# Graph-attention kernel in raw Bass: ordering of same-engine scratch writes on the Pool and Vector queues

A Trainium2 kernel in raw Bass, reviewed for correctness before it was run.

## The reference

~~~python
import numpy as np
import jax
import jax.numpy as jnp
def _softmax(x, axis=-1):
    return jax.nn.softmax(x, axis=axis)
def _gelu(x):
    return jax.nn.gelu(x, approximate=True)
def _silu(x):
    return jax.nn.silu(x)
def _sigmoid(x):
    return jax.nn.sigmoid(x)
def _layernorm(x, axis=-1, eps=1e-05):
    m = jnp.mean(x, axis=axis, keepdims=True)
    v = jnp.var(x, axis=axis, keepdims=True)
    return (x - m) / jnp.sqrt(v + eps)
def _scatter_add(tgt, idx, src, axis=0):
    return tgt.at[idx].add(src)
def _segment_sum(src, seg, n):
    return jax.ops.segment_sum(src, seg, n)
kernel_name = 'mk_adj_preln_d1_adj_r2_fe6a57'
def setup_inputs(seed: int=0):
    np.random.seed(seed)
    _w = jnp.asarray
    def _rec_inputs():
        import jax
        import jax.numpy as jnp
        _gk = jax.random.key(seed)
        x = -1.003e-05 + 0.01 * jax.random.normal(jax.random.fold_in(_gk, 1), (8192, 128), jnp.float32)
        _w = (1.0 + jnp.arange(8192, dtype=jnp.float32)) ** (-0.5)
        _w = _w / _w.mean()
        _pij = jnp.clip(0.00195312 * _w[:, None] * _w[None, :], 0.0, 1.0)
        _a = jax.random.uniform(jax.random.fold_in(_gk, 2), (8192, 8192)) < _pij
        adj = _a.astype(jnp.int32)
        return (x, adj)
    x, adj = _rec_inputs()
    def _L0_gnn_setup():
        import jax, jax.numpy as jnp
        import numpy as np
        EPS = 1e-07
        MAX_NORM = 1.0 - 0.001
        ALPHA = 0.2
        NEG_INF = -9000000000000000.0
        def _proj(x, max_norm=MAX_NORM):
            norm = jnp.clip(jnp.linalg.norm(x, axis=-1, keepdims=True), EPS)
            return jnp.where(norm > max_norm, x / norm * max_norm, x)
        def _logmap0(x):
            norm = jnp.clip(jnp.linalg.norm(x, axis=-1, keepdims=True), EPS, 1.0 - EPS)
            return jnp.arctanh(norm) * x / norm
        def _expmap0(v):
            norm = jnp.clip(jnp.linalg.norm(v, axis=-1, keepdims=True), EPS)
            return jnp.tanh(norm) * v / norm
        key = jax.random.key(seed)
        k1, k2, k3 = jax.random.split(key, 3)
        N, D = (6144, 128)
        x = jax.random.normal(k1, (N, D), dtype=jnp.float32) * 0.01
        adj = jax.random.randint(k2, (N, N), 0, 2, dtype=jnp.int32)
        a = jax.random.normal(k3, (2 * D, 1), dtype=jnp.float32) * 0.2
        a = _proj(a, 0.9)
        return {'x': x, 'adj': adj, 'a': a}
    _L0_gnn_all = _L0_gnn_setup()
    _L0_gnn_in = {k: v for k, v in _L0_gnn_all.items() if k in ('a',)}
    del _L0_gnn_all
    return {'x': x, 'adj': adj, 'L0_gnn_a': _L0_gnn_in['a']}
def reference(x, adj, L0_gnn_a):
    import jax
    import jax.numpy as jnp
    def _L0_gnn_ref(x, adj, a):
        import jax, jax.numpy as jnp
        import numpy as np
        EPS = 1e-07
        MAX_NORM = 1.0 - 0.001
        ALPHA = 0.2
        NEG_INF = -9000000000000000.0
        def _proj(x, max_norm=MAX_NORM):
            norm = jnp.clip(jnp.linalg.norm(x, axis=-1, keepdims=True), EPS)
            return jnp.where(norm > max_norm, x / norm * max_norm, x)
        def _logmap0(x):
            norm = jnp.clip(jnp.linalg.norm(x, axis=-1, keepdims=True), EPS, 1.0 - EPS)
            return jnp.arctanh(norm) * x / norm
        def _expmap0(v):
            norm = jnp.clip(jnp.linalg.norm(v, axis=-1, keepdims=True), EPS)
            return jnp.tanh(norm) * v / norm
        D = a.shape[0] // 2
        x_tan = _logmap0(x)
        wh1 = x_tan @ a[:D]
        wh2 = x_tan @ a[D:]
        e = jax.nn.leaky_relu(wh1 + wh2.T, ALPHA)
        scores = jnp.where(adj > 0, e, NEG_INF)
        attention = jax.nn.softmax(scores, axis=1)
        x_tan_prime = attention @ x_tan
        return _proj(_expmap0(x_tan_prime))
    h = jnp.maximum(_layernorm(x, axis=-1), 0.0)
    x = x + _L0_gnn_ref(h, adj, L0_gnn_a)
    return x
_drawn_inputs = setup_inputs
def setup_inputs(seed=0):
    import zlib
    import numpy as np
    out = dict(_drawn_inputs(seed))
    spreads = {}
    factors = {}
    for name, (base, spread) in spreads.items():
        noise = np.random.default_rng([zlib.crc32(name.encode()), seed]).standard_normal(out[name].shape)
        drawn = base * np.exp(spread * noise) if base else spread * noise
        out[name] = jnp.asarray(drawn.astype(out[name].dtype))
    for name, factor in factors.items():
        out[name] = (out[name] * factor).astype(out[name].dtype)
    return out
~~~

## The kernel before

This version failed with a data race:

~~~text
RaceCondition: Single-core race (core 0)
WRITE(carrier) without proper synchronization with prior op WRITE(carrier) which is Pool instruction #16, but this WRITE is only synchronized with Pool instructions through #11.
Prior Instruction I-425 :  PL TensorTensor wait:S[adj_in0]>=16 out=[dt.float32@carrier_set:[[1, 128], [1, 1]]] in=[dt.float32@half_set:[[2, 128], [1, 1]], dt.float32@half_set+1:[[2, 128], [1, 1]]] op=AluOpType.add 
Current Instruction I-428 :  PL TensorTensor wait:S[adj_in1]>=16 out=[dt.float32@carrier_set:[[1, 128], [1, 1]]] in=[dt.float32@half_set:[[2, 128], [1, 1]], dt.float32@half_set+1:[[2, 128], [1, 1]]] op=AluOpType.add 
~~~

~~~python
from contextlib import ExitStack
import concourse.bass as bass
from concourse import mybir
from concourse.bass import ds
ALU = mybir.AluOpType
ACT = mybir.ActivationFunctionType
AX_X = mybir.AxisListType.X
F32 = mybir.dt.float32
BF16 = mybir.dt.bfloat16
I32 = mybir.dt.int32
RMAX = bass.bass_isa.ReduceOp.max
P = 128
def gat_kernel(nc: bass.Bass, x: bass.AP, adj: bass.AP, att: bass.AP, out: bass.AP,
               a8_dram: bass.AP, brow_dram: bass.AP):
    N, D = x.shape
    NT = N // P
    R = 4
    BLK = R * P
    NB = N // BLK
    QW = 2048
    NQ = N // QW
    SQ = QW // P
    ST = N // P
    RING = NQ + 1
    DV = D + 1
    SLOPE = 0.2
    UP = 1.0 - SLOPE
    LN_EPS = 1e-5
    EPS = 1e-7
    NMAX = 1.0 - 2.0 ** -23
    MAX_NORM = 1.0 - 0.001
    BSC = 2.0 ** -24
    MARGIN = 60.0
    CH = 16
    NCH = NT // CH
    POS = [SQ * q + R * r for q in range(NQ - 1) for r in range(R)] + [ST - 16 + 3 * r for r in range(R)]
    LEAD = 3
    STATS_AT = ST - 4
    assert NB * BLK == N and D == P and ST % 4 == 0
    with ExitStack() as ctx:
        def sb(name, shape, dt=F32):
            return ctx.enter_context(nc.sbuf_tensor(name, shape, dt))
        def psum(name, shape, dt=F32):
            return ctx.enter_context(nc.psum_tensor(name, shape, dt))
        def sem(name):
            return ctx.enter_context(nc.semaphore(name))
        adj_sb = sb("adj_sb", [P, R, QW], I32)
        s_ring = sb("s_ring", [P, RING * R * QW], BF16)
        v = sb("v", [P, NT, DV])
        brow = sb("brow", [P, N], BF16)
        junk = sb("junk", [P, QW], BF16)
        a8row = sb("a8row", [P, 2 * BLK])
        t_sb = sb("t_sb", [P, 2, BLK])
        p_sb = sb("p_sb", [P, 4, BLK])
        diag = sb("diag", [P, 2 * BLK], BF16)
        fdiag = sb("fdiag", [P, BLK])
        musum = sb("musum", [P, DV])
        ident = sb("ident", [P, P])
        identb = sb("identb", [P, P], BF16)
        ones = sb("ones", [P, P])
        half = sb("half", [P, 2])
        avec = sb("avec", [P, 2])
        bns = sb("bns", [P, NT, 6])
        st = sb("st", [P, 16, NT])
        a8 = sb("a8", [P, NT])
        nb8 = sb("nb8", [P, NT])
        bias = sb("bias", [P, NT])
        mx = sb("mx", [P, 4])
        mxg = sb("mxg", [P, 4])
        glob = sb("glob", [P, 4])
        tr_a = sb("tr_a", [NT, P])
        tr_b = sb("tr_b", [NT, P], BF16)
        pm = sb("pm", [P, R, NQ])
        rs = sb("rs", [P, 6, R])
        acc_sb = sb("acc_sb", [P, R, DV])
        xb = sb("xb", [P, R, D])
        ob = sb("ob", [P, R, D])
        carrier = sb("carrier", [P, 1])
        vb = sb("vb", [P, R, D])
        fs = sb("fs", [P, 12, R])
        sq = sb("sq", [P, D])
        h_t = s_ring[:, 0:2 * N].bitcast(F32)
        h_sq = adj_sb[:, 0, 0:CH * D].bitcast(F32)
        mb = [psum(f"mb{i}", [P, 512]) for i in range(4)]
        acc = psum("acc", [P, 4 * 512])
        ab_ps = acc[:, 0:2 * NT].rearrange("p (t k) -> p t k", k=2)
        mu_ps = acc[:, 512:512 + DV]
        tr_ps = acc[:, 1024:1024 + 2 * P]
        x_in = [sem(f"x_in{i}") for i in range(NCH)]
        a_in = sem("a_in")
        adj_in = [sem(f"adj_in{r}") for r in range(R)]
        consts = sem("consts")
        v_ones = sem("v_ones")
        stats_ok = sem("stats_ok")
        rstd_ok = sem("rstd_ok")
        sqrt_ok = sem("sqrt_ok")
        h_ok = sem("h_ok")
        norm_ok = sem("norm_ok")
        ht_ps = sem("ht_ps")
        ht_sb = sem("ht_sb")
        ab_ok = sem("ab_ok")
        log_in = sem("log_in")
        log_ok = sem("log_ok")
        fac_ok = sem("fac_ok")
        v_ok = sem("v_ok")
        mu_ok = sem("mu_ok")
        mx_ok = sem("mx_ok")
        mxg_ok = sem("mxg_ok")
        rows_in = sem("rows_in")
        rows_ps = sem("rows_ps")
        rows_sb = sem("rows_sb")
        rows_out = sem("rows_out")
        brow_in = sem("brow_in")
        a8_in = sem("a8_in")
        dve_c = sem("dve_c")
        pool_c = sem("pool_c")
        act_c = sem("act_c")
        adj_clean = sem("adj_clean")
        signs = sem("signs")
        rowmax = sem("rowmax")
        diag_ok = sem("diag_ok")
        flag_used = sem("flag_used")
        masked = sem("masked")
        t_ok = sem("t_ok")
        exp_ok = sem("exp_ok")
        pv_ok = sem("pv_ok")
        acc_out = sem("acc_out")
        rden_ok = sem("rden_ok")
        vb_ok = sem("vb_ok")
        ss_ok = sem("ss_ok")
        root_in = sem("root_in")
        root_ok = sem("root_ok")
        tanh_in = sem("tanh_in")
        tanh_ok = sem("tanh_ok")
        gain_ok = sem("gain_ok")
        xb_in = sem("xb_in")
        ob_ok = sem("ob_ok")
        out_ok = sem("out_ok")
        x_view = x.rearrange("(t p) d -> p t d", p=P)
        block = ctx.enter_context(nc.Block())
        def vd(t):
            return v[:, t, 0:D]
        @block.sync
        def _(sp):
            for c in range(NCH):
                sp.dma_start(v[:, c * CH:(c + 1) * CH, 0:D],
                             x_view[:, c * CH:(c + 1) * CH, :]).then_inc(x_in[c], 16)
            for k in range(2):
                sp.dma_start(avec[:, k:k + 1], att[k * P:(k + 1) * P, :]).then_inc(a_in, 16)
            def load_item(b, q, r, wait):
                if wait is not None:
                    sp.wait_ge(signs, wait)
                    sp.wait_ge(rowmax, wait)
                sp.dma_start(adj_sb[:, r, :], adj[ds(b * BLK + r * P, P), q * QW:(q + 1) * QW]
                             ).then_inc(adj_in[r], 16)
            sp.wait_ge(norm_ok, 1)
            for r in range(R):
                load_item(0, 0, r, None)
            sp.wait_ge(rows_sb, 2)
            sp.dma_start(a8_dram.rearrange("(t p) -> t p", p=P), tr_a[:, :]).then_inc(rows_out, 16)
            sp.dma_start(brow_dram.rearrange("(t p) -> t p", p=P), tr_b[:, :]).then_inc(rows_out, 16)
            sp.wait_ge(rows_out, 32)
            sp.dma_start(brow[:, :], brow_dram.partition_broadcast(P)).then_inc(brow_in, 16)
            sp.dma_start(a8row[:, 0:BLK], a8_dram[0:BLK].partition_broadcast(P)).then_inc(a8_in, 16)
            for q in range(1, NQ):
                for r in range(R):
                    load_item(0, q, r, R * q + r - R + 1)
            def items(b):
                sp.wait_ge(t_ok, (b - 1) * ST)
                sp.dma_start(a8row[:, ds(b % 2 * BLK, BLK)],
                             a8_dram[ds(b * BLK, BLK)].partition_broadcast(P)).then_inc(a8_in, 16)
                for q in range(NQ):
                    for r in range(R):
                        load_item(b, q, r, b * (R * NQ) + (R * q + r - R + 1))
            def rows(t, b):
                return t[ds(b * BLK, BLK), :].rearrange("(r p) d -> p r d", p=P)
            def load_x(b):
                sp.dma_start(xb[:, :, :], rows(x, b)).then_inc(xb_in, 16)
            def store(b):
                sp.wait_ge(ob_ok, b + 1)
                sp.dma_start(rows(out, b), ob[:, :, :]).then_inc(out_ok, 16)
            items(1)
            load_x(0)
            items(2)
            with sp.Fori(3, NB) as b:
                store(b - 3)
                load_x(b - 2)
                items(b)
            for b in range(NB - 3, NB):
                store(b)
                if b + 1 < NB:
                    load_x(b + 1)
            sp.wait_ge(out_ok, 16 * NB)
        @block.gpsimd
        def _(pool):
            nc.gpsimd.memset(ident[:, :], 0.0).then_inc(pool_c, 1)
            nc.gpsimd.memset(ones[:, :], 1.0)
            nc.gpsimd.memset(half[:, 0:1], 0.5)
            nc.gpsimd.memset(half[:, 1:2], -0.5)
            pool.wait_ge(pool_c, 1)
            nc.gpsimd.affine_select(out=ident[:, :], in_=ident[:, :], compare_op=ALU.not_equal, fill=1.0,
                                    base=0, pattern=[[-1, P]], channel_multiplier=1).then_inc(pool_c, 1)
            pool.wait_ge(pool_c, 2)
            nc.gpsimd.tensor_copy(identb[:, :], ident[:, :]).then_inc(consts, 1)
            nc.gpsimd.memset(v[:, :, D:DV], 1.0).then_inc(v_ones, 1)
            pool.wait_ge(mx_ok, 1)
            nc.gpsimd.partition_all_reduce(mxg[:, 0:3], mx[:, 0:3], P, RMAX).then_inc(mxg_ok, 1)
            def pool_wait(semaphore, count):
                pool.wait_ge(semaphore, count)
                nc.gpsimd.tensor_tensor(carrier[:, :], half[:, 0:1], half[:, 1:2], ALU.add)
            def clean(r, turn):
                pool_wait(adj_in[r], turn)
                nc.gpsimd.tensor_scalar(adj_sb[:, r, :], adj_sb[:, r, :], 1.0, 0.0, ALU.min, ALU.max
                                        ).then_inc(adj_clean, 1)
            for q in range(NQ):
                for r in range(R):
                    clean(r, 16 * (q + 1))
            def weighted(done):
                pool_wait(rden_ok, done)
                for r in range(R):
                    last = nc.gpsimd.tensor_scalar(vb[:, r, :], acc_sb[:, r, 0:D], fs[:, 0, r:r + 1], None,
                                                   ALU.mult)
                last.then_inc(vb_ok, 1)
            def finish(done):
                pool_wait(gain_ok, done)
                pool_wait(out_ok, 16 * (done - 1))
                for r in range(R):
                    nc.gpsimd.tensor_scalar(ob[:, r, :], vb[:, r, :], fs[:, 10, r:r + 1], None, ALU.mult
                                            ).then_inc(pool_c, 1)
                pool.wait_ge(pool_c, 2 + R * done)
                pool.wait_ge(xb_in, 16 * done)
                nc.gpsimd.tensor_tensor(ob[:, :, :], ob[:, :, :], xb[:, :, :], ALU.add).then_inc(ob_ok, 1)
            for q in range(NQ):
                for r in range(R):
                    clean(r, 16 * (NQ + q + 1))
            with pool.Fori(1, NB - 1) as b:
                for q in range(NQ):
                    for r in range(R):
                        clean(r, (b + 1) * (16 * NQ) + 16 * (q + 1))
                    if q == 0:
                        weighted(b)
                finish(b)
            for b in (NB - 1, NB):
                weighted(b)
                finish(b)
        @block.scalar
        def _(act):
            act.wait_ge(stats_ok, 1)
            nc.scalar.activation(st[:, 4, :], st[:, 3, :], ACT.Sqrt).then_inc(sqrt_ok, 1)
            act.wait_ge(rstd_ok, 1)
            for t in range(NT):
                nc.scalar.activation(vd(t), vd(t), ACT.Relu, bias=st[:, 6, t:t + 1],
                                     scale=st[:, 5, t:t + 1]).then_inc(h_ok, 1)
            for g in range(NT // 4):
                act.wait_ge(ht_ps, g + 1)
                nc.scalar.activation(h_t[:, g * 512:(g + 1) * 512], mb[g % 4][:, :], ACT.Copy
                                     ).then_inc(ht_sb, 1)
            act.wait_ge(norm_ok, 1)
            nc.scalar.activation(st[:, 8, :], st[:, 7, :], ACT.Sqrt).then_inc(sqrt_ok, 1)
            act.wait_ge(log_in, 1)
            nc.scalar.activation(st[:, 11, :], st[:, 10, :], ACT.Ln).then_inc(log_ok, 1)
            act.wait_ge(rows_ps, 1)
            nc.scalar.activation(tr_a[:, :], tr_ps[0:NT, 0:P], ACT.Copy).then_inc(rows_sb, 1)
            nc.scalar.activation(tr_b[:, :], tr_ps[0:NT, P:2 * P], ACT.Copy).then_inc(rows_sb, 1)
            def sign(b, q, r):
                act.wait_ge(adj_clean, b * (R * NQ) + (R * q + r + 1))
                if not isinstance(b, int):
                    act.wait_ge(masked, (b - 1) * ST + SQ * q)
                slot = (b * NQ + q) % RING
                nc.scalar.activation(s_ring[:, ds(slot * (R * QW) + r * QW, QW)], adj_sb[:, r, :], ACT.Sign,
                                     bias=half[:, 1:2]).then_inc(signs, 1)
            def exp_step(b, j):
                act.wait_ge(t_ok, b * ST + (j + 1))
                if j >= 4 or not (isinstance(b, int) and b == 0):
                    act.wait_ge(pv_ok, b * ST + (j - 3))
                nc.scalar.activation(p_sb[:, j % 4, :], t_sb[:, j % 2, :], ACT.Exp, bias=bias[:, j:j + 1]
                                     ).then_inc(exp_ok, 1)
            def save_acc(b):
                act.wait_ge(pv_ok, b * ST + ST)
                act.wait_ge(vb_ok, b)
                a = acc[:, ds(b % 2 * 1024, 1024)].rearrange("p (k w) -> p k w", w=512)[:, :, 0:2 * DV]
                for k in range(2):
                    nc.scalar.activation(acc_sb[:, 2 * k:2 * k + 2, :], a[:, k, :].rearrange(
                        "p (r d) -> p r d", d=DV), ACT.Copy).then_inc(acc_out, 1)
            def squares(done):
                act.wait_ge(vb_ok, done)
                for r in range(R):
                    nc.scalar.activation(sq[:, :], vb[:, r, :], ACT.Square, accum_out=fs[:, 1, r:r + 1]
                                         ).then_inc(act_c, 1)
                    act.wait_ge(act_c, done * R - R + r + 1)
                nc.scalar.activation(fs[:, 3, :], fs[:, 1, :], ACT.Sqrt).then_inc(ss_ok, 1)
            def tanh(done):
                act.wait_ge(tanh_in, done)
                nc.scalar.activation(fs[:, 7, :], fs[:, 6, :], ACT.Tanh).then_inc(tanh_ok, 1)
            def act_block(b, items, finish):
                for j in range(ST):
                    if items and j in POS:
                        n = POS.index(j)
                        sign(b + 1, n // R, n % R)
                    if finish and j == 3:
                        save_acc(b - 1)
                    if finish and j == 18:
                        squares(b)
                    if finish and j == 42:
                        tanh(b)
                    exp_step(b, j)
            for q in range(NQ):
                for r in range(R):
                    sign(0, q, r)
            act_block(0, True, False)
            with act.Fori(1, NB - 1) as b:
                act_block(b, True, True)
            act_block(NB - 1, False, True)
            save_acc(NB - 1)
            squares(NB)
            tanh(NB)
        @block.vector
        def _(dve):
            links = [0]
            def link(ins):
                links[0] += 1
                ins.then_inc(dve_c, 1)
                dve.wait_ge(dve_c, links[0])
            V = nc.vector
            for t in range(NT):
                if t % CH == 0:
                    dve.wait_ge(x_in[t // CH], 16)
                last = V.bn_stats(bns[:, t, :], vd(t))
            link(last)
            link(V.tensor_tensor(st[:, 0, :], bns[:, :, 1], bns[:, :, 4], ALU.add))
            link(V.tensor_tensor(st[:, 1, :], bns[:, :, 1], bns[:, :, 4], ALU.subtract))
            link(V.tensor_tensor(st[:, 2, :], bns[:, :, 2], bns[:, :, 5], ALU.add))
            link(V.tensor_tensor(st[:, 1, :], st[:, 1, :], st[:, 1, :], ALU.mult))
            link(V.tensor_scalar(st[:, 2, :], st[:, 2, :], 1.0 / D, LN_EPS, ALU.mult, ALU.add))
            V.scalar_tensor_tensor(st[:, 3, :], st[:, 1, :], 0.25, st[:, 2, :], ALU.mult, ALU.add
                                   ).then_inc(stats_ok, 1)
            dve.wait_ge(sqrt_ok, 1)
            link(V.reciprocal(st[:, 5, :], st[:, 4, :]))
            V.scalar_tensor_tensor(st[:, 6, :], st[:, 0, :], -0.5, st[:, 5, :], ALU.mult, ALU.mult
                                   ).then_inc(rstd_ok, 1)
            for c in range(NCH):
                dve.wait_ge(h_ok, (c + 1) * CH)
                hc = v[:, c * CH:(c + 1) * CH, 0:D]
                hs = h_sq.rearrange("p (t d) -> p t d", d=D)
                link(V.tensor_tensor(hs, hc, hc, ALU.mult))
                link(V.tensor_reduce(st[:, 7, c * CH:(c + 1) * CH], hs, AX_X, ALU.add))
            V.tensor_copy(st[:, 0, :], st[:, 7, :]).then_inc(norm_ok, 1)
            dve.wait_ge(sqrt_ok, 2)
            link(V.tensor_scalar(st[:, 8, :], st[:, 8, :], EPS, NMAX, ALU.max, ALU.min))
            link(V.tensor_scalar(st[:, 9, :], st[:, 8, :], -1.0, 1.0, ALU.mult, ALU.add))
            link(V.reciprocal(st[:, 9, :], st[:, 9, :]))
            V.scalar_tensor_tensor(st[:, 10, :], st[:, 8, :], 1.0, st[:, 9, :], ALU.add, ALU.mult
                                   ).then_inc(log_in, 1)
            link(V.tensor_tensor(st[:, 12, :], st[:, 8, :], st[:, 8, :], ALU.mult))
            link(V.tensor_scalar(st[:, 13, :], st[:, 12, :], 1.0 / 13, 1.0 / 11, ALU.mult, ALU.add))
            for k in (9, 7, 5, 3, 1):
                link(V.tensor_tensor(st[:, 13, :], st[:, 13, :], st[:, 12, :], ALU.mult))
                link(V.tensor_scalar(st[:, 13, :], st[:, 13, :], 1.0 / k, None, ALU.add))
            link(V.reciprocal(st[:, 9, :], st[:, 8, :]))
            dve.wait_ge(log_ok, 1)
            link(V.scalar_tensor_tensor(st[:, 14, :], st[:, 11, :], 0.5, st[:, 9, :], ALU.mult, ALU.mult))
            link(V.tensor_scalar(st[:, 15, :], st[:, 8, :], 0.2, None, ALU.is_lt))
            link(V.tensor_tensor(st[:, 13, :], st[:, 13, :], st[:, 14, :], ALU.subtract))
            link(V.tensor_tensor(st[:, 13, :], st[:, 13, :], st[:, 15, :], ALU.mult))
            link(V.tensor_tensor(st[:, 13, :], st[:, 13, :], st[:, 14, :], ALU.add))
            dve.wait_ge(ab_ok, 1)
            link(V.scalar_tensor_tensor(a8[:, :], ab_ps[:, :, 0], UP, st[:, 13, :], ALU.mult, ALU.mult))
            link(V.tensor_tensor(st[:, 1, :], ab_ps[:, :, 1], st[:, 13, :], ALU.mult))
            link(V.tensor_scalar(st[:, 2, :], st[:, 1, :], -1.0, None, ALU.mult))
            link(V.tensor_reduce(mx[:, 0:1], a8[:, :], AX_X, ALU.max))
            link(V.tensor_reduce(mx[:, 1:2], st[:, 1, :], AX_X, ALU.max))
            V.tensor_reduce(mx[:, 2:3], st[:, 2, :], AX_X, ALU.max).then_inc(mx_ok, 1)
            V.tensor_scalar(nb8[:, :], st[:, 1, :], -UP, None, ALU.mult)
            for t in range(NT):
                last = V.tensor_scalar(vd(t), vd(t), st[:, 13, t:t + 1], None, ALU.mult)
            last.then_inc(v_ok, 1)
            dve.wait_ge(mxg_ok, 1)
            link(V.tensor_tensor(glob[:, 2:3], mxg[:, 0:1], mxg[:, 1:2], ALU.add))
            link(V.scalar_tensor_tensor(glob[:, 3:4], mxg[:, 1:2], SLOPE, glob[:, 2:3], ALU.mult, ALU.max))
            link(V.tensor_scalar(glob[:, 0:1], glob[:, 3:4], MARGIN, None, ALU.add))
            link(V.tensor_scalar(glob[:, 1:2], mxg[:, 2:3], -1.0, -1.0, ALU.mult, ALU.add))
            V.tensor_scalar(bias[:, :], st[:, 1, :], glob[:, 0:1], None, ALU.subtract)
            V.tensor_scalar(st[:, 3, :], st[:, 1, :], glob[:, 1:2], BSC, ALU.subtract, ALU.mult
                            ).then_inc(rows_in, 1)
            def row_max(b, q, r):
                V.tensor_tensor_reduce(junk[:, :], adj_sb[:, r, :], brow[:, q * QW:(q + 1) * QW], 1.0, 0.0,
                                       ALU.mult, ALU.max, pm[:, r, q:q + 1]).then_inc(rowmax, 1)
            dyn = {"base": None}
            def chain(ins, n):
                ins.then_inc(dve_c, 1)
                dve.wait_ge(dve_c, dyn["base"] + n)
            def row_stats(b, nth, n0):
                dve.wait_ge(rowmax, nth * (R * NQ))
                chain(V.tensor_reduce(rs[:, 0, :], pm[:, :, :], AX_X, ALU.max), n0 + 1)
                chain(V.tensor_scalar(rs[:, 1, :], rs[:, 0, :], 0.0, None, ALU.is_le), n0 + 2)
                chain(V.tensor_scalar(rs[:, 2, :], rs[:, 0, :], 1.0 / BSC, glob[:, 1:2], ALU.mult, ALU.add), n0 + 3)
                chain(V.tensor_tensor(rs[:, 3, :], rs[:, 2, :], a8[:, ds(b * R, R)], ALU.add), n0 + 4)
                chain(V.scalar_tensor_tensor(rs[:, 4, :], rs[:, 2, :], SLOPE, rs[:, 3, :], ALU.mult, ALU.max), n0 + 5)
                chain(V.tensor_scalar(rs[:, 5, :], rs[:, 4, :], -1.0, glob[:, 0:1], ALU.mult, ALU.add), n0 + 6)
                if not isinstance(b, int):
                    dve.wait_ge(flag_used, b)
                for r in range(R):
                    V.tensor_scalar(diag[:, ds(b % 2 * BLK + r * P, P)], identb[:, :], rs[:, 5, r:r + 1], None,
                                    ALU.mult)
                for r in range(R):
                    last = V.tensor_scalar(fdiag[:, r * P:(r + 1) * P], ident[:, :], rs[:, 1, r:r + 1], None,
                                           ALU.mult)
                last.then_inc(diag_ok, 1)
            def step(b, j):
                dve.wait_ge(masked, b * ST + (j + 1))
                if j >= 2 or not (isinstance(b, int) and b == 0):
                    dve.wait_ge(exp_ok, b * ST + (j - 1))
                V.scalar_tensor_tensor(t_sb[:, j % 2, :], a8row[:, ds(b % 2 * BLK, BLK)], nb8[:, j:j + 1],
                                       mb[j % 4][:, :], ALU.max, ALU.add).then_inc(t_ok, 1)
            def fin_den(done):
                dve.wait_ge(acc_out, done * 2 + 4)
                V.reciprocal(fs[:, 0, :], acc_sb[:, :, D]).then_inc(rden_ok, 1)
            def fin_root(done, n0):
                dve.wait_ge(ss_ok, done)
                chain(V.tensor_scalar(fs[:, 4, :], fs[:, 3, :], 1e-15, None, ALU.max), n0 + 1)
                chain(V.reciprocal(fs[:, 5, :], fs[:, 4, :]), n0 + 2)
                chain(V.tensor_tensor(fs[:, 5, :], fs[:, 5, :], fs[:, 1, :], ALU.mult), n0 + 3)
                chain(V.tensor_tensor(fs[:, 5, :], fs[:, 5, :], fs[:, 4, :], ALU.add), n0 + 4)
                chain(V.tensor_scalar(fs[:, 5, :], fs[:, 5, :], 0.5, None, ALU.mult), n0 + 5)
                V.tensor_scalar(fs[:, 6, :], fs[:, 5, :], EPS, None, ALU.max).then_inc(tanh_in, 1)
            def fin_gain(done, n0):
                dve.wait_ge(tanh_ok, done)
                chain(V.reciprocal(fs[:, 8, :], fs[:, 6, :]), n0 + 1)
                chain(V.tensor_tensor(fs[:, 8, :], fs[:, 8, :], fs[:, 7, :], ALU.mult), n0 + 2)
                chain(V.tensor_tensor(fs[:, 9, :], fs[:, 8, :], fs[:, 5, :], ALU.mult), n0 + 3)
                chain(V.tensor_scalar(fs[:, 9, :], fs[:, 9, :], EPS, None, ALU.max), n0 + 4)
                chain(V.reciprocal(fs[:, 9, :], fs[:, 9, :]), n0 + 5)
                chain(V.tensor_scalar(fs[:, 9, :], fs[:, 9, :], MAX_NORM, 1.0, ALU.mult, ALU.min), n0 + 6)
                if not isinstance(done, int) or done > 1:
                    dve.wait_ge(ob_ok, done - 1)
                V.tensor_tensor(fs[:, 10, :], fs[:, 8, :], fs[:, 9, :], ALU.mult).then_inc(gain_ok, 1)
            STATS_L, ROOT_L, GAIN_L = 6, 5, 6
            def dve_block(b, items, finish):
                n = 0
                for j in range(ST):
                    if items and j in POS:
                        k = POS.index(j)
                        dve.wait_ge(adj_clean, (b + 1) * (R * NQ) + (k + 1))
                    if finish and j == 8:
                        fin_den(b)
                    if finish and j == 30:
                        fin_root(b, n)
                        n += ROOT_L
                    if finish and j == 46:
                        fin_gain(b, n)
                        n += GAIN_L
                    if items and j == STATS_AT:
                        row_stats(b + 1, b + 2, n)
                        n += STATS_L
                    if j == 0:
                        dve.wait_ge(a8_in, b * 16 + 16)
                    step(b, j)
                    if items and j in POS:
                        row_max(b + 1, k // R, k % R)
                return n
            dve.wait_ge(mu_ok, 1)
            V.tensor_copy(musum[:, :], mu_ps).then_inc(acc_out, 4)
            dve.wait_ge(brow_in, 16)
            for q in range(NQ):
                for r in range(R):
                    dve.wait_ge(adj_clean, R * q + r + 1)
                    row_max(0, q, r)
            dyn["base"] = links[0]
            row_stats(0, 1, 0)
            dyn["base"] = links[0] + STATS_L
            n = dve_block(0, True, False)
            base, per = dyn["base"] + n, STATS_L + ROOT_L + GAIN_L
            with dve.Fori(1, NB - 1) as b:
                dyn["base"] = (b - 1) * per + base
                dve_block(b, True, True)
            dyn["base"] = (NB - 2) * per + base
            n = dve_block(NB - 1, False, True)
            fin_den(NB)
            fin_root(NB, n)
            fin_gain(NB, n + ROOT_L)
        @block.tensor
        def _(pe):
            T = nc.tensor
            pe.wait_ge(consts, 1)
            for g in range(NT // 4):
                pe.wait_ge(h_ok, 4 * g + 4)
                if g >= 4:
                    pe.wait_ge(ht_sb, g - 3)
                for k in range(4):
                    last = T.transpose(mb[g % 4][:, k * P:(k + 1) * P], vd(4 * g + k), ident[:, :])
                last.then_inc(ht_ps, 1)
            pe.wait_ge(a_in, 32)
            for t in range(NT):
                if t % 4 == 0:
                    pe.wait_ge(ht_sb, t // 4 + 1)
                last = T.matmul(ab_ps[:, t, :], h_t[:, t * P:(t + 1) * P], avec[:, :], start=True, stop=True)
            last.then_inc(ab_ok, 1)
            pe.wait_ge(rows_in, 1)
            T.transpose(tr_ps[0:NT, 0:P], a8[:, :], ident[:, :])
            T.transpose(tr_ps[0:NT, P:2 * P], st[:, 3, :], ident[:, :]).then_inc(rows_ps, 1)
            pe.wait_ge(v_ok, 1)
            pe.wait_ge(v_ones, 1)
            for t in range(NT):
                last = T.matmul(mu_ps, ones[:, :], v[:, t, :], start=(t == 0), stop=(t == NT - 1))
            last.then_inc(mu_ok, 1)
            def transpose_step(s, k, free):
                g = s // SQ
                pe.wait_ge(signs, g * R + R)
                pe.wait_ge(diag_ok, s // ST + 1)
                if free is not None:
                    pe.wait_ge(t_ok, free)
                col = (g % RING) * (R * QW) + (s % SQ) * P
                dcol = (s // ST) % 2 * BLK
                for r in range(R):
                    last = T.matmul(mb[k][:, r * P:(r + 1) * P], s_ring[:, ds(col + r * QW, P)],
                                    diag[:, ds(dcol + r * P, P)], start=True, stop=True)
                last.then_inc(masked, 1)
            def product_step(b, j, k):
                pe.wait_ge(exp_ok, b * ST + j + 1)
                for r in range(R):
                    c = b % 2 * 1024 + (r // 2) * 512 + (r % 2) * DV
                    last = T.matmul(acc[:, ds(c, DV)], p_sb[:, k, r * P:(r + 1) * P], v[:, j, :],
                                    start=False, stop=True, skip_group_check=True)
                last.then_inc(pv_ok, 1)
            def open_block(b):
                pe.wait_ge(diag_ok, b + 1)
                pe.wait_ge(acc_out, b * 2 + 2)
                for r in range(R):
                    c = b % 2 * 1024 + (r // 2) * 512 + (r % 2) * DV
                    last = T.matmul(acc[:, ds(c, DV)], fdiag[:, r * P:(r + 1) * P], musum[:, :],
                                    start=(r % 2 == 0), stop=True, skip_group_check=True)
                last.then_inc(flag_used, 1)
            def pe_block(b, last_block):
                open_block(b)
                with pe.Fori(0, ST // 4 - 1) as g:
                    for k in range(4):
                        transpose_step(b * ST + g * 4 + (k + LEAD), (k + LEAD) % 4, b * ST + g * 4 + k)
                        product_step(b, g * 4 + k, k)
                for k in range(4):
                    if k < 4 - LEAD or not last_block:
                        transpose_step(b * ST + (ST - 4 + k + LEAD), (k + LEAD) % 4, b * ST + (ST - 4 + k))
                    product_step(b, ST - 4 + k, k)
            pe.wait_ge(acc_out, 4)
            for s in range(LEAD):
                transpose_step(s, s, None)
            with pe.Fori(0, NB - 1) as b:
                pe_block(b, False)
            pe_block(NB - 1, True)
def kernel(x, adj, L0_gnn_a):
    import numpy as _np
    import concourse.bacc as _bacc
    from concourse import mybir as _mybir
    from concourse.bass_utils import run_bass_kernel_spmd as _run
    nc = _bacc.Bacc("TRN2", target_bir_lowering=False, num_devices=1)
    arrays, args = {}, []
    for name, value in (("x", x), ("adj", adj), ("att", L0_gnn_a)):
        a = _np.ascontiguousarray(value)
        arrays[f"in_{name}_dram"] = a
        args.append(nc.dram_tensor(f"in_{name}_dram", a.shape, _mybir.dt.from_np(a.dtype), kind="ExternalInput").ap())
    n, d = arrays["in_x_dram"].shape
    args.append(nc.dram_tensor("out_0_dram", (n, d), _mybir.dt.float32, kind="ExternalOutput").ap())
    args.append(nc.dram_tensor("a8_rows_dram", (n,), _mybir.dt.float32, kind="Internal").ap())
    args.append(nc.dram_tensor("b_rows_dram", (n,), _mybir.dt.bfloat16, kind="Internal").ap())
    gat_kernel(nc, *args)
    r = _run(nc, [arrays], core_ids=[0])
    return r.results[0]["out_0_dram"]
~~~

## The change

The change orders writes that one engine makes again and again to a scratch tile. On Pool, every `pool_wait` now increments a new semaphore `carry_c` and first waits for the previous `carrier` write, with a running count rebased for each trip of the dynamic loop. On Vector, each `row_max` first waits on `rowmax` for its predecessor, so that writes to `junk` are ordered too. The arithmetic and the pipeline across the five queues stay as they were.

~~~diff
--- before.py
+++ after.py
@@ -113,8 +113,9 @@
         brow_in = sem("brow_in")
         a8_in = sem("a8_in")
         dve_c = sem("dve_c")
         pool_c = sem("pool_c")
+        carry_c = sem("carry_c")
         act_c = sem("act_c")
         adj_clean = sem("adj_clean")
         signs = sem("signs")
         rowmax = sem("rowmax")
@@ -204,11 +205,14 @@
             nc.gpsimd.tensor_copy(identb[:, :], ident[:, :]).then_inc(consts, 1)
             nc.gpsimd.memset(v[:, :, D:DV], 1.0).then_inc(v_ones, 1)
             pool.wait_ge(mx_ok, 1)
             nc.gpsimd.partition_all_reduce(mxg[:, 0:3], mx[:, 0:3], P, RMAX).then_inc(mxg_ok, 1)
+            carried = {"base": 0, "n": 0}
             def pool_wait(semaphore, count):
                 pool.wait_ge(semaphore, count)
-                nc.gpsimd.tensor_tensor(carrier[:, :], half[:, 0:1], half[:, 1:2], ALU.add)
+                pool.wait_ge(carry_c, carried["base"] + carried["n"])
+                nc.gpsimd.tensor_tensor(carrier[:, :], half[:, 0:1], half[:, 1:2], ALU.add).then_inc(carry_c, 1)
+                carried["n"] += 1
             def clean(r, turn):
                 pool_wait(adj_in[r], turn)
                 nc.gpsimd.tensor_scalar(adj_sb[:, r, :], adj_sb[:, r, :], 1.0, 0.0, ALU.min, ALU.max
                                         ).then_inc(adj_clean, 1)
@@ -232,15 +236,19 @@
                 nc.gpsimd.tensor_tensor(ob[:, :, :], ob[:, :, :], xb[:, :, :], ALU.add).then_inc(ob_ok, 1)
             for q in range(NQ):
                 for r in range(R):
                     clean(r, 16 * (NQ + q + 1))
+            before, per_block = carried["n"], R * NQ + 3
             with pool.Fori(1, NB - 1) as b:
+                carried.update(base=(b - 1) * per_block + before, n=0)
                 for q in range(NQ):
                     for r in range(R):
                         clean(r, (b + 1) * (16 * NQ) + 16 * (q + 1))
                     if q == 0:
                         weighted(b)
                 finish(b)
+                assert carried["n"] == per_block
+            carried.update(base=0, n=(NB - 2) * per_block + before)
             for b in (NB - 1, NB):
                 weighted(b)
                 finish(b)
         @block.scalar
@@ -440,8 +448,9 @@
                 for j in range(ST):
                     if items and j in POS:
                         k = POS.index(j)
                         dve.wait_ge(adj_clean, (b + 1) * (R * NQ) + (k + 1))
+                        dve.wait_ge(rowmax, (b + 1) * (R * NQ) + k)
                     if finish and j == 8:
                         fin_den(b)
                     if finish and j == 30:
                         fin_root(b, n)
@@ -463,8 +472,10 @@
             dve.wait_ge(brow_in, 16)
             for q in range(NQ):
                 for r in range(R):
                     dve.wait_ge(adj_clean, R * q + r + 1)
+                    if R * q + r:
+                        dve.wait_ge(rowmax, R * q + r)
                     row_max(0, q, r)
             dyn["base"] = links[0]
             row_stats(0, 1, 0)
             dyn["base"] = links[0] + STATS_L
~~~

## The check

The check is the build for the chip, then a run in the instruction-level simulator with its race detector on. The run must end, and the outputs must be finite and agree with the reference within bounds. The ways it can end:

A. it passes
B. a data race: two accesses to the same memory (SBUF, PSUM or DRAM) that nothing orders, a PSUM bank conflict among them
C. a semaphore race: a wait that different increments can meet, or an increment or clear that is not ordered with a wait and can change what the wait sees
D. deadlock or hang: instructions wait on each other for ever, whether the build finds the cycle, the simulator stops, or the run times out
E. NaN or inf turns up in an output or on the way
F. wrong values: finite, but they differ from the reference by more than the check allows
G. a read of memory that was never written or still holds another tile's data, or an access out of bounds
H. the build refuses the kernel: no space, an operand or instruction that the hardware rules do not allow, or a check of the builder such as low-precision accumulation
I. the chip stops the program with an error

## The review, before the run

Sizes: NT=64, NB=16, NQ=4, R=4, ST=64, RING=5. POS holds 16 entries from 0 to 57.

**carry_c.** The two static clean loops make 32 calls, so `before`=32. One loop trip makes 16 cleans, one call in `weighted` and two in `finish`. That is 19 = `R * NQ + 3`, and the assert confirms it. `Fori(1, NB - 1)` runs 14 trips with base `(b - 1) * 19 + 32`. After the loop n = 14·19+32 = 298, which matches. Each wait equals the number of earlier carriers, all earlier on the same queue, so it orders the writes and cannot block.

**junk.** In the prologue item 4q+r waits for 4q+r. In block b item k waits for 16(b+1)+k, exactly the earlier `row_max` count. The next block's `pm` writes follow the chained reduce in `row_stats`.

**Other same-engine rewrites.**
- `ob`: `pool_c >= 2 + R * done` orders scale before add. `out_ok` orders the next block.
- `vb`: `gain_ok` reaches back through tanh and squares to `vb_ok`.
- `sq`: `act_c` at 4(done−1)+r+1 is right.
- `rs` and `fs`: 6, 5 and 6 links, 17 per block, match `per`. Block 0 uses 6.
- `fdiag`: static `row_stats(1, ...)` skips `flag_used`. By j=60 Vector has waited for masked≥60, and PE issued all but the first three of those steps after `open_block(0)`. Safe.
- `s_ring`: static `sign(1, q, r)` skips `masked`. At j=16q ACT already has t_ok≥16q, hence masked≥16q, which frees group q−1. The dynamic wait asks the same.
- `t_sb` is freed by exp_ok≥j−1, `p_sb` by pv_ok≥j−3, and `mb` by t_ok≥s−3.
- `acc_sb` is freed by vb_ok≥b.

**PSUM.** Four `mb` banks and four `acc` banks fill the eight. `open_block` needs acc_out≥2b+2, which is 4 plus two per saved block up to b−2. `start=(r % 2 == 0)` clears a bank once and the second group overwrites clear bits. The Trainium skill's PSUM page allows that idiom when the columns are disjoint, and 0:129 and 129:258 are. ACT reads the half that PE is not accumulating.

**Aliases.** `h_t` covers ring slots 0 and 1. Its PE reads precede `ab_ok`, and sign reaches that through adj_clean, Pool and mx_ok. `h_sq` is finished before `norm_ok`, which the first adjacency load waits for.

**DMA semaphores.** `adj_in[r]` has one load in flight, since signs and rowmax ≥ I−3 free the slot. `xb_in` and `out_ok` are serialised through `ob_ok`. `a_in` and `rows_out` are waited at full totals.

The least trusted place is `a8_in`. `items(b)` issues its row after `sp.wait_ge(t_ok, (b - 1) * ST)`, behind which Vector has waited on `a8_in` only for row b−2. No wait on `a8_in` for row b−1 need have been met when row b is issued on the same semaphore. The skill's DMA page warns about two DMAs sharing one semaphore. In the schedule, row b−1 is issued a whole block earlier; for b=1, twelve adjacency loads separate the two rows. The data should be there, but a strict semaphore checker could object.

**Deadlock.** At block b, j=0, Vector needs item (b+1,0,0). SP first needs ob_ok≥b−1, from `gain_ok` at j=46 of block b−1, then t_ok≥64b. Both are behind it. `weighted(b)` needs rden_ok at j=8, while Vector has needed only three cleans of q=0. No cycle found.

**Numerics.** Dropping 0.2·wh1 per row is exact for softmax. The bf16 shift is constant per row and cancels. Non-edges end at or below about −120 and underflow to zero. Isolated rows take `musum` over N through `fdiag`. `NMAX` equals float32 1−1e-7. The operands and layouts are unchanged and already built.

A 62%, B 12%, C 12%, D 4%, E 2%, F 5%, G 1%, H 1%, I 1%.

Forecast: A

## The result

The version passed the check.

## Why

The earlier run settles what was wrong. Its report says the second `carrier` write was "only synchronized with Pool instructions through #11", while the prior write was "Pool instruction #16". So the check does not accept program order on Pool as ordering between two writes of one tile. Waiting on `adj_in[r]` gives no such order, because the first four loads, `load_item(0, 0, r, None)`, do not depend on `carrier`.

**`carrier`.** Each write now ends in `.then_inc(carry_c, 1)`, and the next one first meets `pool.wait_ge(carry_c, carried["base"] + carried["n"])`.
- The two static clean loops make 32 writes.
- A trip makes 16 in `clean`, one in `weighted` and two in `finish`, which is 19 = `R * NQ + 3`.
- `Fori(1, NB - 1)` with NB=16 runs 14 trips, so the tail starts at 14·19+32 = 298.

Every wait asks for exactly the writes already queued before it. A step of 20 would hang at the start of the second trip, which would ask for 52 with 51 given. A step of 18 would ask for 50 there, and from then on in the loop no `carry_c` wait would cover the write just before it. `assert carried["n"] == per_block` stops either slip at build. The rebase after the loop has no such assert.

**`junk`.** `row_max` writes it every time on Vector. The prologue waits for `R * q + r`, and block b waits for `(b + 1) * (R * NQ) + k`. Both equal the number of earlier `row_max` calls. One more would make Vector wait for its own increment, and one less would no longer cover the previous write. In the prologue no other wait covers it; inside a block the `exp_ok` wait in `step` comes from a later Vector step than the previous `row_max`. Moving to the next block keeps the count, since 16(b+1)+16 is the next block's value at k=0.

**Single-buffered `fdiag`.** The static `row_stats(1, ...)` skips `flag_used`. It runs at j=60, after step 59 waited for `masked` ≥ 60. PE issues all but the first three of those steps after `open_block(0)`, and matmuls complete in order. Later calls wait on `flag_used` for the block before.

**`s_ring`.** The static `sign(1, q, r)` skips `masked`, but ACT's `exp_step` before j=16q has waited for `t_ok` ≥ 16q. Vector raised that only after `masked` ≥ 16q. Group q−1, whose slot is rewritten, is therefore consumed.

**PSUM accumulators.** `start=(r % 2 == 0)` clears each bank once, and the second group uses columns 129 to 257 against 0 to 128. `start` on both would clear the first group's bits, and its next product would overwrite the seed.

**What stays open.** The earlier run stopped at `carrier`, so no run shows whether the `junk` waits were needed; a version with only the Pool half is not run. On `a8_in`, `items(b)` waits for `t_ok` ≥ (b−1)·64, behind which Vector has waited on `a8_in` only for row b−2. No wait on `a8_in` need cover row b−1 when row b is issued, but the waits in `load_item` prove adjacency loads that SP queued behind it. The check reported nothing, but the output does not say whether its rules take those loads as proof for row b−1.

## On a chip

The Trainium skill's DMA page says that two DMAs in flight on one semaphore can satisfy a wait before the first has fully landed. By the code, no wait on `a8_in` itself rules this out before row b is issued, though adjacency loads that SP queued behind row b−1 have been waited for by then. No run on a chip is shown, so this and the timing remain open.

## The review in hindsight

The forecast was right. The step that decided it was counting `carry_c` through all three regions (32 before the loop, 19 per trip, 298 after), then matching the `rowmax` waits to the earlier `row_max` calls. That showed the reported race closed, and the like case on `junk` with it. The walk through the other tiles that one engine rewrites (`ob`, `vb`, `sq`, `rs`, `fs`) asked the natural next question, whether another race stood behind the first.

The doubt about `a8_in` was fair as reading: no wait on `a8_in` itself need cover row b−1 when row b is issued, though the waits in `load_item` prove adjacency loads queued behind it. The check did not object, and the review had already weighed the long gap between the two rows.

There are two small flaws. The 12% for a data race is tied to no place, and the review names no buffer that it expects to race. The review also never used the earlier trace's wording, which shows that same-engine writes on Pool are held to a semaphore, the reason the `junk` waits may matter on Vector.

## What to carry to other kernels

When a race detector reports two writes of a scratch tile on one engine, look for every other tile that an engine other than PE rewrites without reading, and give each write that no other wait already orders a wait on its predecessor's increment or an explicit drain. Count the new semaphore through the code before the loop, one trip, and the code after it: too low a base can bring the race back, too high a base hangs when the same queue makes the increments. An assert on the increments per trip guards the step but not the rebase after the loop. For DMA semaphores, check that a row is known to have landed before the next DMA on that semaphore is issued, or that the wait takes the full total.
